# Raw-Bass kernel for four chained graph layers: five hand-synchronised engine programs, batches in pairs, hi/lo float32r operands

A Trainium2 kernel in raw Bass, reviewed for correctness before it was run.

## The reference

~~~python
import numpy as np
import jax
import jax.numpy as jnp
def _softmax(x, axis=-1):
    return jax.nn.softmax(x, axis=axis)
def _gelu(x):
    return jax.nn.gelu(x, approximate=True)
def _silu(x):
    return jax.nn.silu(x)
def _sigmoid(x):
    return jax.nn.sigmoid(x)
def _layernorm(x, axis=-1, eps=1e-05):
    m = jnp.mean(x, axis=axis, keepdims=True)
    v = jnp.var(x, axis=axis, keepdims=True)
    return (x - m) / jnp.sqrt(v + eps)
def _scatter_add(tgt, idx, src, axis=0):
    return tgt.at[idx].add(src)
def _segment_sum(src, seg, n):
    return jax.ops.segment_sum(src, seg, n)
kernel_name = 'mk_adj_resnorm_d4_adj_r2_f11c4b'
def setup_inputs(seed: int=0):
    np.random.seed(seed)
    _w = jnp.asarray
    def _rec_inputs():
        import jax
        import jax.numpy as jnp
        _gk = jax.random.key(seed)
        x = -0.003407 + 1.001 * jax.random.normal(jax.random.fold_in(_gk, 1), (8, 1024, 64), jnp.float32)
        _w = (1.0 + jnp.arange(1024, dtype=jnp.float32)) ** (-0.5)
        _w = _w / _w.mean()
        _pij = jnp.clip(0.00390625 * _w[:, None] * _w[None, :], 0.0, 1.0)
        _a = jax.random.uniform(jax.random.fold_in(_gk, 2), (8, 1024, 1024)) < _pij
        _a = jnp.logical_or(_a, jnp.swapaxes(_a, -1, -2))
        _a = jnp.logical_or(_a, jnp.eye(1024, dtype=bool))
        _af = _a.astype(jnp.float32)
        _af = _af * jax.random.uniform(jax.random.fold_in(_gk, 3), (8, 1024, 1024), jnp.float32, 0.05, 0.999994)
        adj = _af
        _nm = jnp.ones((8, 1024), dtype=bool)
        nodemask = jnp.where(_nm, 1.0, 0.0).astype(jnp.float32)
        return (x, adj, nodemask)
    x, adj, nodemask = _rec_inputs()
    def _L0_gnn_setup():
        import jax, jax.numpy as jnp
        import numpy as np
        B, N, H = (4, 256, 64)
        key = jax.random.key(seed)
        ks = jax.random.split(key, 11)
        s = 0.05
        return {'t': jnp.float32(0.5), 'h': jax.random.normal(ks[0], (B, N, H), dtype=jnp.float32), 'adjacency': jax.random.uniform(ks[1], (B, N, N), dtype=jnp.float32), 'W1': jax.random.normal(ks[2], (2 * H, H), dtype=jnp.float32) * s, 'b1': jax.random.normal(ks[3], (H,), dtype=jnp.float32) * s, 'W2': jax.random.normal(ks[4], (H, H), dtype=jnp.float32) * s, 'b2': jax.random.normal(ks[5], (H,), dtype=jnp.float32) * s, 'E1': jax.random.normal(ks[6], (2 * H, H), dtype=jnp.float32) * s, 'be1': jax.random.normal(ks[7], (H,), dtype=jnp.float32) * s, 'E2': jax.random.normal(ks[8], (H, 1), dtype=jnp.float32) * s, 'be2': jax.random.normal(ks[9], (1,), dtype=jnp.float32) * s}
    _L0_gnn_all = _L0_gnn_setup()
    _L0_gnn_in = {k: v for k, v in _L0_gnn_all.items() if k in ('t', 'W1', 'b1', 'W2', 'b2', 'E1', 'be1', 'E2', 'be2')}
    del _L0_gnn_all
    def _L1_gnn_setup():
        import jax, jax.numpy as jnp
        import numpy as np
        key = jax.random.key(seed)
        k1, k2, k3, k4 = jax.random.split(key, 4)
        B, N, F_in, F_out = (8, 2048, 64, 64)
        stdv = 1.0 / np.sqrt(F_out)
        inputs = jax.random.normal(k1, (B, N, F_in), dtype=jnp.float32)
        adj = jax.random.uniform(k2, (B, N, N), dtype=jnp.float32)
        weight = jax.random.uniform(k3, (F_in, F_out), minval=-stdv, maxval=stdv, dtype=jnp.float32)
        bias = jax.random.uniform(k4, (F_out,), minval=-stdv, maxval=stdv, dtype=jnp.float32)
        return {'input': inputs, 'adj': adj, 'weight': weight, 'bias': bias}
    _L1_gnn_all = _L1_gnn_setup()
    _L1_gnn_in = {k: v for k, v in _L1_gnn_all.items() if k in ('weight', 'bias')}
    del _L1_gnn_all
    def _L2_gnn_setup():
        import jax, jax.numpy as jnp
        import numpy as np
        NUM_LAYERS = 3
        IN_DIM, HID, LAT = (64, 128, 32)
        B, N = (32, 512)
        NORM_FACTOR = 1.0
        key = jax.random.key(seed)
        ks = jax.random.split(key, 8)
        x = jax.random.normal(ks[0], (B, N, IN_DIM), dtype=jnp.float32)
        adj = jax.random.uniform(ks[1], (B, N, N), dtype=jnp.float32)
        node_mask = jnp.ones((B, N, 1), dtype=jnp.float32)
        s_in = 1.0 / np.sqrt(IN_DIM)
        s_h = 1.0 / np.sqrt(HID)
        W_embed = jax.random.uniform(ks[2], (IN_DIM, HID), jnp.float32, -s_in, s_in)
        Wl = jax.random.uniform(ks[3], (NUM_LAYERS, HID, HID), jnp.float32, -s_h, s_h)
        bl = jax.random.uniform(ks[4], (NUM_LAYERS, HID), jnp.float32, -s_h, s_h)
        W_proj = jax.random.uniform(ks[5], (HID, 2 * LAT), jnp.float32, -s_h, s_h)
        b_proj = jax.random.uniform(ks[6], (2 * LAT,), jnp.float32, -s_h, s_h)
        return {'node_features': x, 'adjacency_matrix': adj, 'node_mask': node_mask, 'W_embed': W_embed, 'Wl': Wl, 'bl': bl, 'W_proj': W_proj, 'b_proj': b_proj}
    _L2_gnn_all = _L2_gnn_setup()
    _L2_gnn_in = {k: v for k, v in _L2_gnn_all.items() if k in ('W_embed', 'Wl', 'bl', 'W_proj', 'b_proj')}
    del _L2_gnn_all
    def _L3_gnn_setup():
        import jax, jax.numpy as jnp
        import numpy as np
        NORM = 1.0
        def _glorot(key, shape):
            fan_in, fan_out = shape
            lim = float(np.sqrt(6.0 / (fan_in + fan_out)))
            return jax.random.uniform(key, shape, jnp.float32, -lim, lim)
        def _gcn_layer(h, adj, W, b):
            msg = h @ W + b
            agg = jnp.einsum('bij,bjd->bid', adj, msg) / NORM
            return jax.nn.relu(agg)
        key = jax.random.key(seed)
        ks = jax.random.split(key, 12)
        B, N = (8, 1024)
        latent, hidden, out_dim = (64, 128, 64)
        inp = {'latent_features': jax.random.normal(ks[0], (B, N, latent), jnp.float32), 'adjacency_matrix': jax.random.uniform(ks[1], (B, N, N), jnp.float32), 'node_mask': jnp.ones((B, N, 1), jnp.float32), 'W0': _glorot(ks[2], (latent, hidden)), 'b0': jnp.zeros((hidden,), jnp.float32), 'W1': _glorot(ks[3], (hidden, hidden)), 'b1': jnp.zeros((hidden,), jnp.float32), 'W2': _glorot(ks[4], (hidden, hidden)), 'b2': jnp.zeros((hidden,), jnp.float32), 'Wout': _glorot(ks[5], (hidden, out_dim)), 'bout': jnp.zeros((out_dim,), jnp.float32)}
        return inp
    _L3_gnn_all = _L3_gnn_setup()
    _L3_gnn_in = {k: v for k, v in _L3_gnn_all.items() if k in ('W0', 'b0', 'W1', 'b1', 'W2', 'b2', 'Wout', 'bout')}
    del _L3_gnn_all
    return {'x': x, 'adj': adj, 'nodemask': nodemask, 'L0_gnn_t': _L0_gnn_in['t'], 'L0_gnn_W1': _L0_gnn_in['W1'], 'L0_gnn_b1': _L0_gnn_in['b1'], 'L0_gnn_W2': _L0_gnn_in['W2'], 'L0_gnn_b2': _L0_gnn_in['b2'], 'L0_gnn_E1': _L0_gnn_in['E1'], 'L0_gnn_be1': _L0_gnn_in['be1'], 'L0_gnn_E2': _L0_gnn_in['E2'], 'L0_gnn_be2': _L0_gnn_in['be2'], 'L1_gnn_weight': _L1_gnn_in['weight'], 'L1_gnn_bias': _L1_gnn_in['bias'], 'L2_gnn_W_embed': _L2_gnn_in['W_embed'], 'L2_gnn_Wl': _L2_gnn_in['Wl'], 'L2_gnn_bl': _L2_gnn_in['bl'], 'L2_gnn_W_proj': _L2_gnn_in['W_proj'], 'L2_gnn_b_proj': _L2_gnn_in['b_proj'], 'L3_gnn_W0': _L3_gnn_in['W0'], 'L3_gnn_b0': _L3_gnn_in['b0'], 'L3_gnn_W1': _L3_gnn_in['W1'], 'L3_gnn_b1': _L3_gnn_in['b1'], 'L3_gnn_W2': _L3_gnn_in['W2'], 'L3_gnn_b2': _L3_gnn_in['b2'], 'L3_gnn_Wout': _L3_gnn_in['Wout'], 'L3_gnn_bout': _L3_gnn_in['bout']}
def reference(x, adj, nodemask, L0_gnn_t, L0_gnn_W1, L0_gnn_b1, L0_gnn_W2, L0_gnn_b2, L0_gnn_E1, L0_gnn_be1, L0_gnn_E2, L0_gnn_be2, L1_gnn_weight, L1_gnn_bias, L2_gnn_W_embed, L2_gnn_Wl, L2_gnn_bl, L2_gnn_W_proj, L2_gnn_b_proj, L3_gnn_W0, L3_gnn_b0, L3_gnn_W1, L3_gnn_b1, L3_gnn_W2, L3_gnn_b2, L3_gnn_Wout, L3_gnn_bout):
    import jax
    import jax.numpy as jnp
    def _L0_gnn_ref(t, h, adjacency, W1, b1, W2, b2, E1, be1, E2, be2):
        import jax, jax.numpy as jnp
        import numpy as np
        B, N, H = (4, 256, 64)
        messages = jnp.einsum('bij,bjh->bih', adjacency, h)
        node_in = jnp.concatenate([h, messages], axis=-1)
        dh = jnp.tanh(node_in @ W1 + b1) @ W2 + b2
        hd = h.shape[-1]
        pi = h @ E1[:hd]
        pj = h @ E1[hd:]
        eh = jnp.tanh(pi[:, :, None, :] + pj[:, None, :, :] + be1)
        edge_updates = (eh @ E2)[..., 0] + be2[0]
        _ = adjacency + edge_updates
        return dh
    def _L1_gnn_ref(input, adj, weight, bias):
        import jax, jax.numpy as jnp
        import numpy as np
        support = jnp.einsum('bni,io->bno', input, weight)
        out = jnp.einsum('bnm,bmo->bno', adj, support)
        return out + bias
    def _L2_gnn_ref(node_features, adjacency_matrix, node_mask, W_embed, Wl, bl, W_proj, b_proj):
        import jax, jax.numpy as jnp
        import numpy as np
        NUM_LAYERS = 3
        IN_DIM, HID, LAT = (64, 128, 32)
        B, N = (32, 512)
        NORM_FACTOR = 1.0
        h = jnp.einsum('bni,ih->bnh', node_features, W_embed)
        for i in range(NUM_LAYERS):
            msg = jnp.einsum('bnh,hk->bnk', h, Wl[i]) + bl[i]
            agg = jnp.einsum('bnm,bmk->bnk', adjacency_matrix, msg) / NORM_FACTOR
            h = jax.nn.relu(agg)
        mean_logvar = jnp.einsum('bnh,hk->bnk', h, W_proj) + b_proj
        return mean_logvar * node_mask
    def _L3_gnn_ref(latent_features, adjacency_matrix, node_mask, W0, b0, W1, b1, W2, b2, Wout, bout):
        import jax, jax.numpy as jnp
        import numpy as np
        NORM = 1.0
        def _glorot(key, shape):
            fan_in, fan_out = shape
            lim = float(np.sqrt(6.0 / (fan_in + fan_out)))
            return jax.random.uniform(key, shape, jnp.float32, -lim, lim)
        def _gcn_layer(h, adj, W, b):
            msg = h @ W + b
            agg = jnp.einsum('bij,bjd->bid', adj, msg) / NORM
            return jax.nn.relu(agg)
        h = _gcn_layer(latent_features, adjacency_matrix, W0, b0)
        h = _gcn_layer(h, adjacency_matrix, W1, b1)
        h = _gcn_layer(h, adjacency_matrix, W2, b2)
        return (h @ Wout + bout) * node_mask
    x = _layernorm(x + _L0_gnn_ref(L0_gnn_t, x, adj, L0_gnn_W1, L0_gnn_b1, L0_gnn_W2, L0_gnn_b2, L0_gnn_E1, L0_gnn_be1, L0_gnn_E2, L0_gnn_be2), axis=-1)
    x = _layernorm(x + _L1_gnn_ref(x, adj, L1_gnn_weight, L1_gnn_bias), axis=-1)
    x = _layernorm(x + _L2_gnn_ref(x, adj, nodemask[..., None], L2_gnn_W_embed, L2_gnn_Wl, L2_gnn_bl, L2_gnn_W_proj, L2_gnn_b_proj), axis=-1)
    x = _layernorm(x + _L3_gnn_ref(x, adj, nodemask[..., None], L3_gnn_W0, L3_gnn_b0, L3_gnn_W1, L3_gnn_b1, L3_gnn_W2, L3_gnn_b2, L3_gnn_Wout, L3_gnn_bout), axis=-1)
    return x
_drawn_inputs = setup_inputs
def setup_inputs(seed=0):
    import zlib
    import numpy as np
    out = dict(_drawn_inputs(seed))
    spreads = {'L3_gnn_b0': (0.0, 0.1),
     'L3_gnn_b1': (0.0, 0.1),
     'L3_gnn_b2': (0.0, 0.8),
     'L3_gnn_bout': (0.0, 0.8)}
    factors = {}
    for name, (base, spread) in spreads.items():
        noise = np.random.default_rng([zlib.crc32(name.encode()), seed]).standard_normal(out[name].shape)
        drawn = base * np.exp(spread * noise) if base else spread * noise
        out[name] = jnp.asarray(drawn.astype(out[name].dtype))
    for name, factor in factors.items():
        out[name] = (out[name] * factor).astype(out[name].dtype)
    return out
~~~

## The kernel

A first version; none has passed the check yet.

The kernel runs four graph networks, each followed by residual and layernorm, over eight batches taken two at a time, so that one batch's matmuls cover the other's vector and scalar work. Most matmul operands are split into a rounded float32r part and a remainder, so that float32r products reach near-fp32 accuracy. The adjacency is loaded once per batch and kept on chip in both parts. The first layers of the encoder and decoder aggregate the 64-wide input first and add the bias through adjacency row sums. All ordering is by semaphores with counts computed from the pair index.

~~~python
from contextlib import ExitStack
import numpy as np
import concourse.bass as bass
from concourse import mybir
P = 128
B, N, D, HID = 8, 1024, 64, 128
CH = N // P
HALF = N // 2
HC = CH // 2
PAIRS = B // 2
SLOTS = CH // 2
EPS = 1e-5
F32 = mybir.dt.float32
F32R = mybir.dt.float32r
ALU = mybir.AluOpType
ACT = mybir.ActivationFunctionType
AX_X = mybir.AxisListType.X
WIDE = ["ones", "ident", "w1b", "w1a", "enc1", "enc2", "dec0", "dec1", "dec2"]
NARROW = ["w2", "gcn", "proj", "dout"]
COL = {n: i * P for i, n in enumerate(WIDE)}
COL |= {n: len(WIDE) * P + i * D for i, n in enumerate(NARROW)}
N_SPLIT = len(WIDE) * P + len(NARROW) * D
COL["enc0"] = N_SPLIT
N_W = N_SPLIT + P
COL["embedT"], COL["enc0w"] = N_SPLIT, N_SPLIT + P
N_STAGE = N_SPLIT + 2 * P
N_EXACT = 2 * P
BCOL = {"enc1": 0, "enc2": 128, "dec1": 256, "dec2": 384, "w2": 512, "gcn": 576, "proj": 640, "dout": 704,
        "tanh": 768, "enc0": 769, "dec0": 770}
N_BIAS = 771
FIRST_AT, SECOND_AT, XT_AT = 7, 22, 26
LN_OF = {0: 0, 1: 1, 4: 2, 7: 3}
LIFT_OF = {2: 0, 5: 1}
MSG_OF = {2: 0, 3: 1, 5: 2, 6: 3}
LIFT_W = {2: "enc0", 5: "dec0"}
MSG_W = {2: "enc1", 3: "enc2", 5: "dec1", 6: "dec2"}
NODE_W = {1: "gcn", 4: "proj", 7: "dout"}
NARROW_K = (0, 1, 2, 5)
ORDER = [(k, s) for k in range(8) for s in range(2)]
FILLS = []
for _k, _s in ORDER:
    FILLS.append((_k, _s, "agg"))
    if _k == 1:
        FILLS.append((_k, _s, "rowsum"))
    if _k in LIFT_OF:
        FILLS.append((_k, _s, "lift"))
def graph_networks(nc: bass.Bass, x, adj_t, mask, weights, biases, out):
    with ExitStack() as ctx:
        def sb(name, shape, dt=F32):
            return ctx.enter_context(nc.sbuf_tensor(name, shape, dt))
        def sem(name):
            return ctx.enter_context(nc.semaphore(name))
        def sems(name, n):
            return [sem(f"{name}{i}") for i in range(n)]
        a_hi = [sb(f"a_hi{s}", [P, CH, N], F32R) for s in range(2)]
        a_lo = [sb(f"a_lo{s}", [P, CH, N], F32R) for s in range(2)]
        raw = sb("raw", [P, CH, N])
        stat = [sb(f"stat{s}", [P, CH, 2 * HID], F32R) for s in range(2)]
        feat_hi = sb("feat_hi", [P, N], F32R)
        feat_lo = sb("feat_lo", [P, N], F32R)
        stacked = sb("stacked", [P, N], F32R)
        rows = [sb(f"rows{s}", [P, N]) for s in range(2)]
        work = sb("work", [P, N])
        xn = [sb(f"xn{s}", [P, CH, D]) for s in range(2)]
        x_in = sb("x_in", [P, CH, D])
        spare = sb("spare", [P, CH, D])
        mk = [sb(f"mk{s}", [P, CH]) for s in range(2)]
        w_hi = sb("w_hi", [P, N_W], F32R)
        w_lo = sb("w_lo", [P, N_W - N_EXACT], F32R)
        bias = sb("bias", [P, N_BIAS])
        ln_s = sb("ln_s", [P, CH])
        ln_q = sb("ln_q", [P, CH])
        ln_d = sb("ln_d", [P, CH])
        ln_r = sb("ln_r", [P, CH])
        eps = sb("eps", [P, 1])
        stage_w = raw[:, CH - 2:CH, :].rearrange("p c n -> p (c n)")
        y = work[:, 0:HALF].rearrange("p (c d) -> p c d", d=D)
        sq = work[:, HALF:N].rearrange("p (c d) -> p c d", d=D)
        agg = [ctx.enter_context(nc.psum_tensor(f"agg{s}", [P, N], F32)) for s in range(2)]
        den = [ctx.enter_context(nc.psum_tensor(f"den{s}", [P, N], F32)) for s in range(2)]
        w_loaded = sem("w_loaded")
        w_rounded = sem("w_rounded")
        w_product = sem("w_product")
        w_ready = sem("w_ready")
        bias_loaded = sem("bias_loaded")
        x_loaded = sem("x_loaded")
        mask_loaded = sems("mask_loaded", 2)
        raw_loaded = sems("raw_loaded", SLOTS)
        out_stored = sem("out_stored")
        a_freed = sems("a_freed", 2)
        a_hi_ready = sems("a_hi_ready", SLOTS)
        a_lo_ready = sems("a_lo_ready", SLOTS)
        rows_added = sem("rows_added")
        bias_masked = sem("bias_masked")
        xb_ready = sems("xb_ready", 2)
        agg_done = sems("agg_done", 2)
        xt_done = sems("xt_done", 2)
        pre_done = sems("pre_done", 2)
        node_done = sems("node_done", 2)
        rows_done = sems("rows_done", 2)
        lift_done = sems("lift_done", 2)
        msg_done = sems("msg_done", 2)
        xt_ready = sems("xt_ready", 2)
        tanh_done = sems("tanh_done", 2)
        tanh_rounded = sems("tanh_rounded", 2)
        tanh_split = sems("tanh_split", 2)
        feat_hi_ready = sem("feat_hi_ready")
        feat_lo_ready = sem("feat_lo_ready")
        rows_ready = sems("rows_ready", 2)
        lifted = sems("lifted", 2)
        msg_biased = sems("msg_biased", 2)
        stat_hi_ready = sems("stat_hi_ready", 2)
        stat_ready = sems("stat_ready", 2)
        y_masked = sem("y_masked")
        y_done = sems("y_done", 2)
        ln_sum = sem("ln_sum")
        ln_centered = sem("ln_centered")
        ln_squared = sem("ln_squared")
        ln_sqsum = sem("ln_sqsum")
        ln_std = sem("ln_std")
        ln_rstd = sem("ln_rstd")
        ln_scaled = sem("ln_scaled")
        def wait(eng, semaphore, value):
            if not (isinstance(value, int) and value == 0):
                eng.wait_ge(semaphore, value)
        def batch(s, u):
            return u * 2 + s
        def n_agg(k, h, u):
            return u * 16 + (2 * k + h + 1)
        def n_stat(k, h, u):
            return u * 16 + (2 * k + h + 1)
        def n_node(k, u):
            return u * 4 + (LN_OF[k] + 1)
        def n_half(h, u):
            return u * 2 + (h + 1)
        def n_lift(k, h, u):
            return u * 4 + (2 * LIFT_OF[k] + h + 1)
        def n_msg(k, h, u):
            return u * 8 + (2 * MSG_OF[k] + h + 1)
        def n_ln(k, s, u):
            return u * 8 + (2 * LN_OF[k] + s + 1)
        def n_fill(k, s, kind, h, u):
            return u * (2 * len(FILLS)) + (2 * FILLS.index((k, s, kind)) + h + 1)
        def cols(h):
            return slice(h * HALF, (h + 1) * HALF)
        def per_node(a):
            return a.unsqueeze(2).to_broadcast([P, CH, D])
        def per_feature(name):
            return bias[:, BCOL[name]:BCOL[name] + D].unsqueeze(1).to_broadcast([P, CH, D])
        def stat_hi(s, k, h):
            return stat[s][:, h * HC:(h + 1) * HC, 0:D if k in NARROW_K else HID]
        def stat_lo(s, k, h):
            w = D if k in NARROW_K else HID
            return stat[s][:, h * HC:(h + 1) * HC, w:2 * w]
        def half_of(a, h):
            return a[:, h * HC:(h + 1) * HC, :]
        def feat_read(eng, k, s, kind, h, u):
            if kind == "rowsum":
                wait(eng, rows_done[s], n_half(h, u))
            elif kind == "lift":
                wait(eng, msg_done[s], n_msg(k, h, u))
            elif k == 0:
                wait(eng, pre_done[s], n_half(h, u))
            elif k in LIFT_OF:
                wait(eng, lift_done[s], n_lift(k, h, u))
            elif k in MSG_OF:
                wait(eng, msg_done[s], n_msg(k, h, u))
            else:
                wait(eng, node_done[s], n_node(k, u))
        block = ctx.enter_context(nc.Block())
        @block.sync
        def _(sp):
            def load_raw(s, u, first=False):
                b = batch(s, u)
                if not first:
                    wait(sp, a_lo_ready[0], b)
                for j in range(SLOTS):
                    if not first:
                        wait(sp, rows_added, (b - 1) * (CH - 1) + (2 * j + 1))
                        if j > 0:
                            wait(sp, a_lo_ready[j], b)
                    elif j == SLOTS - 1:
                        sp.wait_ge(w_ready, 1)
                    sp.dma_start(raw[:, 2 * j:2 * j + 2, :], adj_t[b, :, 2 * j:2 * j + 2, :]).then_inc(raw_loaded[j], 16)
            def load_x(s, u, last_s=None, last_u=None):
                if last_s is not None:
                    wait(sp, xb_ready[last_s], last_u * 4 + 1)
                    wait(sp, stat_ready[last_s], n_stat(0, 1, last_u))
                sp.dma_start(x_in[:], x[batch(s, u)]).then_inc(x_loaded, 16)
            def load_mask(s, u):
                wait(sp, y_done[s], u * 4)
                sp.dma_start(mk[s][:], mask[batch(s, u)]).then_inc(mask_loaded[s], 16)
            def store(s, u):
                wait(sp, ln_scaled, n_ln(7, s, u))
                sp.dma_start(out[batch(s, u)], spare[:]).then_inc(out_stored, 16)
            sp.dma_start(stage_w[:, 0:N_STAGE], weights).then_inc(w_loaded, 16)
            load_x(0, 0)
            sp.dma_start(bias[:], biases).then_inc(bias_loaded, 16)
            load_raw(0, 0, first=True)
            load_mask(0, 0)
            load_mask(1, 0)
            load_x(1, 0, 0, 0)
            load_raw(1, 0)
            def pair(u, more):
                if more:
                    load_raw(0, u + 1)
                    load_x(0, u + 1, 1, u)
                store(0, u)
                if more:
                    load_mask(0, u + 1)
                    load_raw(1, u + 1)
                    load_x(1, u + 1, 0, u + 1)
                store(1, u)
                if more:
                    load_mask(1, u + 1)
            with sp.Fori(0, PAIRS - 1) as u:
                pair(u, True)
            pair(PAIRS - 1, False)
            sp.wait_ge(out_stored, 16 * B)
        @block.gpsimd
        def _(pool):
            def add_rows(s, u, j):
                b = batch(s, u)
                wait(pool, raw_loaded[j], (b + 1) * 16)
                at = b * (CH - 1) + 2 * j
                if j == 0:
                    wait(pool, lifted[s], u * 4)
                    nc.gpsimd.tensor_tensor(rows[s][:], raw[:, 0], raw[:, 1], ALU.add).then_inc(rows_added, 1)
                    return
                for c in range(2):
                    wait(pool, rows_added, at - 1 + c)
                    nc.gpsimd.tensor_tensor(rows[s][:], rows[s][:], raw[:, 2 * j + c], ALU.add).then_inc(rows_added, 1)
            def take_batch(s, u):
                j = SLOTS - 1
                for i in range(j):
                    add_rows(s, u, i)
                wait(pool, a_hi_ready[j], batch(s, u) + 1)
                nc.gpsimd.tensor_tensor(a_lo[s][:, 2 * j:2 * j + 2], raw[:, 2 * j:2 * j + 2],
                                        a_hi[s][:, 2 * j:2 * j + 2].bitcast(F32), ALU.subtract).then_inc(a_lo_ready[j], 1)
                add_rows(s, u, j)
            def residual0(s, u):
                wait(pool, x_loaded, (batch(s, u) + 1) * 16)
                wait(pool, y_done[s], u * 4)
                nc.gpsimd.tensor_tensor(xn[s][:], x_in[:], per_feature("w2"), ALU.add).then_inc(xb_ready[s], 1)
            def residual(s, u, k):
                if k > 0:
                    n = u * 4 + (2 * (LN_OF[k] - 1) + s + 1)
                    wait(pool, mask_loaded[s], (u + 1) * 16)
                    wait(pool, out_stored, u * 32)
                    wait(pool, xb_ready[1 - s], n_node(k, u) + s)
                    nc.gpsimd.tensor_tensor(spare[:], per_node(mk[s][:]), per_feature("proj" if k == 1 else "dout"),
                                            ALU.mult).then_inc(bias_masked, 1)
                    pool.wait_ge(bias_masked, n)
                wait(pool, stat_ready[s], n_stat(k + 1, 1, u))
                term = per_feature("gcn") if k == 0 else spare[:]
                nc.gpsimd.tensor_tensor(xn[s][:], xn[s][:], term, ALU.add).then_inc(xb_ready[s], 1)
            pool.wait_ge(bias_loaded, 16)
            residual0(0, 0)
            take_batch(0, 0)
            residual0(1, 0)
            take_batch(1, 0)
            def pair(u, more):
                for k in (0, 1, 4):
                    for s in range(2):
                        residual(s, u, k)
                if more:
                    for s in range(2):
                        take_batch(s, u + 1)
                        residual0(s, u + 1)
            with pool.Fori(0, PAIRS - 1) as u:
                pair(u, True)
            pair(PAIRS - 1, False)
        @block.scalar
        def _(act):
            def split_adj(s, u, freed):
                b = batch(s, u)
                for j in range(SLOTS):
                    wait(act, raw_loaded[j], (b + 1) * 16)
                    if freed is not None:
                        if j < SLOTS - 1:
                            wait(act, a_freed[s], freed * (SLOTS - 1) + (j + 1))
                        else:
                            wait(act, agg_done[s], n_agg(7, 1, freed))
                    nc.scalar.activation(a_hi[s][:, 2 * j:2 * j + 2], raw[:, 2 * j:2 * j + 2], ACT.Copy).then_inc(a_hi_ready[j], 1)
            def round_x(s, u, last):
                wait(act, x_loaded, (batch(s, u) + 1) * 16)
                if last is not None:
                    wait(act, agg_done[s], n_agg(7, 1, last))
                for h in range(2):
                    nc.scalar.activation(stat_hi(s, 0, h), half_of(x_in, h), ACT.Copy).then_inc(stat_hi_ready[s], 1)
            def fill(k, s, kind, u):
                at = FILLS.index((k, s, kind))
                for h in range(2):
                    if at:
                        feat_read(act, *FILLS[at - 1], h, u)
                    else:
                        wait(act, node_done[1], u * 4)
                    if kind == "agg":
                        wait(act, agg_done[s], n_agg(k, h, u))
                        source, fn = agg[s][:, cols(h)], (ACT.Copy if k in NARROW_K else ACT.Relu)
                    elif kind == "lift":
                        wait(act, lifted[s], n_lift(k, h, u))
                        source, fn = work[:, cols(h)], ACT.Relu
                    else:
                        wait(act, rows_added, (batch(s, u) + 1) * (CH - 1))
                        source, fn = rows[s][:, cols(h)], ACT.Copy
                    nc.scalar.activation(feat_hi[:, cols(h)], source, fn).then_inc(feat_hi_ready, 1)
            def norm(k, s, u):
                i = n_ln(k, s, u)
                wait(act, ln_centered, i)
                nc.scalar.activation(sq, y, ACT.Square).then_inc(ln_squared, 1)
                wait(act, ln_sqsum, i)
                nc.scalar.activation(ln_d[:], ln_q[:], ACT.Sqrt, bias=eps[:, 0:1], scale=1.0 / D).then_inc(ln_std, 1)
                if k < 7:
                    wait(act, ln_scaled, i)
                    for h in range(2):
                        nc.scalar.activation(stat_hi(s, k + 1, h), half_of(xn[s], h), ACT.Copy).then_inc(stat_hi_ready[s], 1)
            def round_msg(k, s, u):
                for h in range(2):
                    wait(act, msg_biased[s], n_msg(k, h, u))
                    nc.scalar.activation(stat_hi(s, k + 1, h), work[:, cols(h)].rearrange("p (c n) -> p c n", n=HID),
                                         ACT.Copy).then_inc(stat_hi_ready[s], 1)
            def finish(k, s, u):
                if k == 0:
                    wait(act, node_done[1 - s], (u * 4) if s == 0 else n_node(0, u))
                    wait(act, xt_done[s], u + 1)
                    nc.scalar.activation(stacked[:], den[s][:], ACT.Copy).then_inc(xt_ready[s], 1)
                fill(k, s, "agg", u)
                if k == 0:
                    wait(act, ln_scaled, u * 8 + s)
                    for h in range(2):
                        wait(act, pre_done[s], n_half(h, u))
                        nc.scalar.activation(work[:, cols(h)], den[s][:, cols(h)], ACT.Tanh,
                                             bias=bias[:, BCOL["tanh"]:BCOL["tanh"] + 1]).then_inc(tanh_done[s], 1)
                if k == 1:
                    fill(k, s, "rowsum", u)
                    for h in range(2):
                        wait(act, rows_done[s], n_half(h, u))
                        nc.scalar.activation(rows[s][:, cols(h)], agg[s][:, cols(h)], ACT.Copy).then_inc(rows_ready[s], 1)
                if k in LIFT_OF:
                    fill(k, s, "lift", u)
                if k in MSG_OF:
                    round_msg(k, s, u)
                if k in LN_OF:
                    norm(k, s, u)
            act.wait_ge(w_rounded, 1)
            round_x(0, 0, None)
            split_adj(0, 0, None)
            act.wait_ge(bias_loaded, 16)
            round_x(1, 0, None)
            split_adj(1, 0, None)
            def pair(u, more):
                for k, s in ORDER:
                    finish(k, s, u)
                    if more and k == 7:
                        round_x(s, u + 1, u)
                        split_adj(s, u + 1, u)
            with act.Fori(0, PAIRS - 1) as u:
                pair(u, True)
            pair(PAIRS - 1, False)
        @block.vector
        def _(dve):
            def split_adj(s, u):
                b = batch(s, u)
                for j in range(SLOTS - 1):
                    wait(dve, a_hi_ready[j], b + 1)
                    nc.vector.tensor_tensor(a_lo[s][:, 2 * j:2 * j + 2], raw[:, 2 * j:2 * j + 2],
                                            a_hi[s][:, 2 * j:2 * j + 2].bitcast(F32), ALU.subtract).then_inc(a_lo_ready[j], 1)
            def split_stat(s, u, k, source):
                for h in range(2):
                    wait(dve, stat_hi_ready[s], n_stat(k, h, u))
                    nc.vector.tensor_tensor(stat_lo(s, k, h), source(h), stat_hi(s, k, h).bitcast(F32),
                                            ALU.subtract).then_inc(stat_ready[s], 1)
            def fill(k, s, kind, u):
                for h in range(2):
                    wait(dve, feat_hi_ready, n_fill(k, s, kind, h, u))
                    hi, lo = feat_hi[:, cols(h)].bitcast(F32), feat_lo[:, cols(h)]
                    if kind == "agg" and k not in NARROW_K:
                        ins = nc.vector.scalar_tensor_tensor(out=lo, in0=agg[s][:, cols(h)], scalar=0.0, in1=hi,
                                                             op0=ALU.max, op1=ALU.subtract)
                    elif kind == "lift":
                        ins = nc.vector.scalar_tensor_tensor(out=lo, in0=work[:, cols(h)], scalar=0.0, in1=hi,
                                                             op0=ALU.max, op1=ALU.subtract)
                    else:
                        source = agg[s] if kind == "agg" else rows[s]
                        ins = nc.vector.tensor_tensor(lo, source[:, cols(h)], hi, ALU.subtract)
                    ins.then_inc(feat_lo_ready, 1)
            def add_row_bias(k, s, u):
                for h in range(2):
                    if k == 2:
                        wait(dve, rows_ready[s], n_half(h, u))
                    wait(dve, lift_done[s], n_lift(k, h, u))
                    b = BCOL[LIFT_W[k]]
                    nc.vector.scalar_tensor_tensor(out=work[:, cols(h)], in0=rows[s][:, cols(h)], scalar=bias[:, b:b + 1],
                                                   in1=den[s][:, cols(h)], op0=ALU.mult, op1=ALU.add).then_inc(lifted[s], 1)
            def add_msg_bias(k, s, u):
                source = agg[s] if k in LIFT_OF else den[s]
                b = BCOL[MSG_W[k]]
                b_all = bias[:, b:b + HID].unsqueeze(1).to_broadcast([P, HC, HID])
                for h in range(2):
                    wait(dve, msg_done[s], n_msg(k, h, u))
                    nc.vector.tensor_tensor(work[:, cols(h)].rearrange("p (c n) -> p c n", n=HID),
                                            source[:, cols(h)].rearrange("p (c n) -> p c n", n=HID),
                                            b_all, ALU.add).then_inc(msg_biased[s], 1)
                split_stat(s, u, k + 1, lambda h: work[:, cols(h)].rearrange("p (c n) -> p c n", n=HID))
            def norm(k, s, u):
                i = n_ln(k, s, u)
                source = (agg if k == 0 else den)[s][:, 0:HALF].rearrange("p (c d) -> p c d", d=D)
                wait(dve, node_done[s], n_node(k, u))
                if k < 4:
                    wait(dve, xb_ready[s], n_node(k, u))
                    nc.vector.tensor_tensor(y, source, xn[s][:], ALU.add).then_inc(y_done[s], 1)
                else:
                    wait(dve, mask_loaded[s], (u + 1) * 16)
                    nc.vector.tensor_tensor(y, source, per_node(mk[s][:]), ALU.mult).then_inc(y_masked, 1)
                    wait(dve, y_masked, u * 4 + (2 * (LN_OF[k] - 2) + s + 1))
                    wait(dve, xb_ready[s], n_node(k, u))
                    nc.vector.tensor_tensor(y, y, xn[s][:], ALU.add).then_inc(y_done[s], 1)
                wait(dve, y_done[s], n_node(k, u))
                nc.vector.tensor_reduce(ln_s[:], y, AX_X, ALU.add).then_inc(ln_sum, 1)
                wait(dve, ln_sum, i)
                nc.vector.scalar_tensor_tensor(out=y, in0=per_node(ln_s[:]), scalar=-1.0 / D, in1=y,
                                               op0=ALU.mult, op1=ALU.add).then_inc(ln_centered, 1)
                wait(dve, ln_squared, i)
                nc.vector.tensor_reduce(ln_q[:], sq, AX_X, ALU.add).then_inc(ln_sqsum, 1)
                wait(dve, ln_std, i)
                nc.vector.reciprocal(ln_r[:], ln_d[:]).then_inc(ln_rstd, 1)
                wait(dve, ln_rstd, i)
                if k < 7:
                    nc.vector.tensor_tensor(xn[s][:], y, per_node(ln_r[:]), ALU.mult).then_inc(ln_scaled, 1)
                    wait(dve, ln_scaled, i)
                    split_stat(s, u, k + 1, lambda h: half_of(xn[s], h))
                else:
                    wait(dve, out_stored, batch(s, u) * 16)
                    for r in range(2):
                        wait(dve, xb_ready[r], n_node(7, u))
                    nc.vector.tensor_tensor(spare[:], y, per_node(ln_r[:]), ALU.mult).then_inc(ln_scaled, 1)
            def finish(k, s, u):
                fill(k, s, "agg", u)
                if k == 0:
                    for h in range(2):
                        wait(dve, tanh_done[s], n_half(h, u))
                        nc.vector.tensor_copy(stacked[:, cols(h)], work[:, cols(h)]).then_inc(tanh_rounded[s], 1)
                    for h in range(2):
                        wait(dve, tanh_rounded[s], n_half(h, u))
                        nc.vector.tensor_tensor(stacked[D:P, cols(h)], work[D:P, cols(h)],
                                                stacked[D:P, cols(h)].bitcast(F32), ALU.subtract).then_inc(tanh_split[s], 1)
                if k == 1:
                    fill(k, s, "rowsum", u)
                if k in LIFT_OF:
                    add_row_bias(k, s, u)
                    fill(k, s, "lift", u)
                if k in MSG_OF:
                    add_msg_bias(k, s, u)
                if k in LN_OF:
                    norm(k, s, u)
            nc.vector.memset(eps[:], EPS)
            dve.wait_ge(w_loaded, 16)
            nc.vector.tensor_copy(w_hi[:, 0:N_SPLIT], stage_w[:, 0:N_SPLIT]).then_inc(w_rounded, 1)
            dve.wait_ge(w_rounded, 1)
            nc.vector.tensor_tensor(w_lo[:, 0:N_SPLIT - N_EXACT], stage_w[:, N_EXACT:N_SPLIT],
                                    w_hi[:, N_EXACT:N_SPLIT].bitcast(F32), ALU.subtract)
            dve.wait_ge(w_product, 1)
            nc.vector.tensor_copy(w_hi[:, N_SPLIT:N_W], den[0][:, 0:P]).then_inc(w_rounded, 1)
            dve.wait_ge(w_rounded, 2)
            nc.vector.tensor_tensor(w_lo[:, N_SPLIT - N_EXACT:N_W - N_EXACT], den[0][:, 0:P], w_hi[:, N_SPLIT:N_W].bitcast(F32),
                                    ALU.subtract).then_inc(w_ready, 1)
            dve.wait_ge(x_loaded, 16)
            split_stat(0, 0, 0, lambda h: half_of(x_in, h))
            split_adj(0, 0)
            dve.wait_ge(x_loaded, 32)
            split_stat(1, 0, 0, lambda h: half_of(x_in, h))
            split_adj(1, 0)
            def pair(u, more):
                for k, s in ORDER:
                    finish(k, s, u)
                    if more and k == 7:
                        split_stat(s, u + 1, 0, lambda h: half_of(x_in, h))
                        split_adj(s, u + 1)
            with dve.Fori(0, PAIRS - 1) as u:
                pair(u, True)
            pair(PAIRS - 1, False)
        @block.tensor
        def _(pe):
            def w(part, name, width=P):
                at = COL[name] - (N_EXACT if part is w_lo else 0)
                return part[:, at:at + width]
            def feature_layer(target, terms, h, done):
                for i, (wt, src) in enumerate(terms):
                    ins = nc.tensor.matmul(target[:, cols(h)], wt, src[:, cols(h)], start=(i == 0), stop=(i == len(terms) - 1))
                ins.then_inc(done, 1)
            def node_layer(target, name, width, h, done=None):
                for c in range(h * HC, (h + 1) * HC):
                    at = slice(c * P, (c + 1) * P)
                    for i, (a, b) in enumerate([(feat_hi, w_hi), (feat_lo, w_hi), (feat_hi, w_lo)]):
                        ins = nc.tensor.matmul(target[:, c * width:(c + 1) * width], a[:, at], w(b, name, width),
                                               start=(i == 0), stop=(i == 2))
                if done is not None:
                    ins.then_inc(done, 1)
            def first_dense(k, s, u):
                def filled(h):
                    wait(pe, feat_lo_ready, n_fill(k, s, "agg", h, u))
                if k == 0:
                    wait(pe, xt_ready[s], u + 1)
                    for h in range(2):
                        filled(h)
                        feature_layer(den[s], [(w(w_hi, "w1b"), feat_hi), (w(w_hi, "w1b"), feat_lo), (w(w_lo, "w1b"), feat_hi),
                                               (w(w_hi, "w1a"), stacked), (w(w_lo, "w1a"), stacked)], h, pre_done[s])
                elif k in LIFT_OF:
                    n = LIFT_W[k]
                    for h in range(2):
                        filled(h)
                        feature_layer(den[s], [(w(w_hi, n), feat_hi), (w(w_hi, n), feat_lo), (w(w_lo, n), feat_hi)], h, lift_done[s])
                elif k in MSG_OF:
                    for h in range(2):
                        filled(h)
                        node_layer(den[s], MSG_W[k], HID, h, msg_done[s])
                else:
                    for h in range(2):
                        filled(h)
                        node_layer(den[s], NODE_W[k], D, h, node_done[s] if h else None)
            def second_dense(k, s, u):
                if k == 0:
                    for h in range(2):
                        wait(pe, tanh_split[s], n_half(h, u))
                        for c in range(h * HC, (h + 1) * HC):
                            for i, part in enumerate((w_hi, w_lo)):
                                ins = nc.tensor.matmul(agg[s][:, c * D:(c + 1) * D], stacked[:, c * P:(c + 1) * P],
                                                       w(part, "w2", D), start=(i == 0), stop=(i == 1))
                    ins.then_inc(node_done[s], 1)
                elif k == 1:
                    for h in range(2):
                        wait(pe, feat_lo_ready, n_fill(k, s, "rowsum", h, u))
                        feature_layer(agg[s], [(w(w_hi, "ones"), feat_hi), (w(w_hi, "ones"), feat_lo)], h, rows_done[s])
                elif k in LIFT_OF:
                    for h in range(2):
                        wait(pe, feat_lo_ready, n_fill(k, s, "lift", h, u))
                        node_layer(agg[s], MSG_W[k], HID, h, msg_done[s])
            def transpose_x(s, u):
                wait(pe, y_done[s], u * 4)
                for c in range(CH):
                    ins = nc.tensor.matmul(den[s][:, c * P:(c + 1) * P], stat[s][:, c, 0:P], w(w_hi, "ident"), start=True, stop=True)
                ins.then_inc(xt_done[s], 1)
            def aggregate(k, s, u, start, stop):
                if k in NARROW_K:
                    terms = [(a_hi, slice(0, P)), (a_lo, slice(0, P))]
                else:
                    terms = [(a_hi, slice(0, P)), (a_hi, slice(P, 2 * P)), (a_lo, slice(0, P))]
                last = len(terms) - 1
                if k == 0:
                    steps = [(c, i, h) for c in range(CH) for i in range(len(terms)) for h in range(2)]
                else:
                    steps = [(c, i, h) for h in range(2) for c in range(CH) for i in range(len(terms))]
                for n, (c, i, h) in list(enumerate(steps))[start:stop]:
                    if n == 0 or (c == HC and i == 0 and h == 0):
                        wait(pe, stat_ready[s], n_stat(k, c // HC, u))
                    if k == 2 and c == 0 and i == 0:
                        wait(pe, rows_ready[s], n_half(h, u))
                    if k == 0 and c % 2 == 0 and i == 0 and h == 0:
                        wait(pe, a_lo_ready[c // 2], batch(s, u) + 1)
                    src, at = terms[i]
                    ins = nc.tensor.matmul(agg[s][:, cols(h)], stat[s][:, c, at], src[s][:, c, cols(h)],
                                           start=(c == 0 and i == 0), stop=(c == CH - 1 and i == last))
                    if c == CH - 1 and i == last:
                        ins.then_inc(agg_done[s], 1)
                    elif k == 7 and h == 1 and c % 2 == 1 and i == last:
                        ins.then_inc(a_freed[s], 1)
            def stage(k, s, u, k0, s0, u0):
                aggregate(k, s, u, 0, FIRST_AT)
                first_dense(k0, s0, u0)
                aggregate(k, s, u, FIRST_AT, SECOND_AT)
                second_dense(k0, s0, u0)
                aggregate(k, s, u, SECOND_AT, XT_AT)
                if k == 0:
                    transpose_x(s, u)
                aggregate(k, s, u, XT_AT, None)
            pe.wait_ge(w_loaded, 16)
            nc.tensor.matmul(den[0][:, 0:P], stage_w[:, COL["embedT"]:COL["embedT"] + P],
                             stage_w[:, COL["enc0w"]:COL["enc0w"] + P], start=True, stop=True).then_inc(w_product, 1)
            pe.wait_ge(w_ready, 1)
            aggregate(0, 0, 0, 0, XT_AT)
            transpose_x(0, 0)
            aggregate(0, 0, 0, XT_AT, None)
            def pair(u, more):
                for (k0, s0), (k, s) in zip(ORDER, ORDER[1:]):
                    stage(k, s, u, k0, s0, u)
                if more:
                    stage(0, 0, u + 1, 7, 1, u)
                else:
                    first_dense(7, 1, u)
            with pe.Fori(0, PAIRS - 1) as u:
                pair(u, True)
            pair(PAIRS - 1, False)
def kernel(**inputs):
    import concourse.bacc as bacc
    from concourse.bass_utils import run_bass_kernel_spmd
    a = {k: np.asarray(v) for k, v in inputs.items()}
    def nodes(v):
        return np.ascontiguousarray(v.reshape(B, CH, P, -1).transpose(0, 2, 1, 3))
    def twice(v):
        return np.concatenate([v, v], axis=0)
    w1 = a["L0_gnn_W1"]
    parts = {
        "ones": np.ones((P, P), np.float32), "ident": np.eye(P, dtype=np.float32),
        "w1b": np.tile(w1[D:], (2, 2)), "w1a": np.tile(w1[:D], (2, 2)),
        "enc1": a["L2_gnn_Wl"][1], "enc2": a["L2_gnn_Wl"][2],
        "dec0": twice(a["L3_gnn_W0"]), "dec1": a["L3_gnn_W1"], "dec2": a["L3_gnn_W2"],
        "w2": twice(a["L0_gnn_W2"]), "gcn": twice(a["L1_gnn_weight"]),
        "proj": a["L2_gnn_W_proj"], "dout": a["L3_gnn_Wout"],
    }
    embed = a["L2_gnn_W_embed"].T
    weights = np.concatenate([parts[n] for n in WIDE + NARROW] + [embed, embed, a["L2_gnn_Wl"][0]], axis=1)
    along = [a["L2_gnn_bl"][1], a["L2_gnn_bl"][2], a["L3_gnn_b1"], a["L3_gnn_b2"],
             a["L0_gnn_b2"], a["L1_gnn_bias"], a["L2_gnn_b_proj"], a["L3_gnn_bout"]]
    down = [np.tile(a["L0_gnn_b1"], 2), a["L2_gnn_bl"][0], a["L3_gnn_b0"]]
    biases = np.concatenate([np.tile(np.concatenate(along), (P, 1)), np.stack(down, axis=1)], axis=1)
    arrays = {
        "x": nodes(a["x"]),
        "adj_t": nodes(a["adj"].transpose(0, 2, 1)),
        "mask": np.ascontiguousarray(a["nodemask"].reshape(B, CH, P).transpose(0, 2, 1)),
        "weights": np.ascontiguousarray(weights),
        "biases": np.ascontiguousarray(biases),
    }
    nc = bacc.Bacc("TRN2", target_bir_lowering=False, num_devices=1, dynamic_dma_scratch_size=1024)
    aps = {n: nc.dram_tensor(n, v.shape, mybir.dt.from_np(v.dtype), kind="ExternalInput").ap() for n, v in arrays.items()}
    out = nc.dram_tensor("out", (B, P, CH, D), F32, kind="ExternalOutput").ap()
    graph_networks(nc, aps["x"], aps["adj_t"], aps["mask"], aps["weights"], aps["biases"], out)
    r = run_bass_kernel_spmd(nc, [arrays], core_ids=[0])
    return np.ascontiguousarray(r.results[0]["out"].transpose(0, 2, 1, 3)).reshape(B, N, D)
~~~

## The check

The check is the build for the chip, then a run in the instruction-level simulator with its race detector on. The run must end, and the outputs must be finite and agree with the reference within bounds. The ways it can end:

A. it passes
B. a data race: two accesses to the same memory (SBUF, PSUM or DRAM) that nothing orders, a PSUM bank conflict among them
C. a semaphore race: a wait that different increments can meet, or an increment or clear that is not ordered with a wait and can change what the wait sees
D. deadlock or hang: instructions wait on each other for ever, whether the build finds the cycle, the simulator stops, or the run times out
E. NaN or inf turns up in an output or on the way
F. wrong values: finite, but they differ from the reference by more than the check allows
G. a read of memory that was never written or still holds another tile's data, or an access out of bounds
H. the build refuses the kernel: no space, an operand or instruction that the hardware rules do not allow, or a check of the builder such as low-precision accumulation
I. the chip stops the program with an error

## The review, before the run

**Space.** The SBUF tensors sum to 227,536 bytes per partition: 131,072 for `a_hi`/`a_lo`, 32,768 for `raw`, 16,384 for `stat`, and the rest small. The Trainium skill's SBUF page gives 224 KiB, which is 229,376 bytes. With `dynamic_dma_scratch_size=1024`, about 800 bytes remain. This fits, but with little room for constants or padding. PSUM is exactly eight banks. There are 71 named semaphores.

**raw.** The staged weights occupy slot 3 (1664 of 2048 columns). Its first adjacency load waits for `w_ready`, which follows PE's product and both DVE reads. Later loads wait for `a_lo_ready[j]` and `rows_added` at `(b-1)*7 + 2j+1`. Pool adds 1+2+2+2 = 7 per batch, so the counts agree.

**a_hi, a_lo.** `a_freed` rises at chunks 1, 3 and 5 of the `h == 1` pass of layer 7, three per pair. Slot 3 uses `agg_done` instead. DVE and Pool write `a_lo` only after `a_hi_ready`, so they inherit ACT's wait.

**feat_hi, feat_lo.** FILLS has 22 entries, 44 increments per pair. ACT overwrites a half only after `feat_read` shows that PE consumed the previous fill. DVE's read of that half is implied, since PE waited for `feat_lo_ready`.

**work.** It serves tanh, lift, message, `y` and `sq`.
- Tanh waits for `ln_scaled >= u*8+s`, so the previous norm is finished.
- Message writes wait for `msg_done` per half, after both lift readers.
- DVE moves past a message only after `stat_hi_ready`, so ACT has read it.

**stacked.** The transposed x is replaced by tanh only after `pre_done` for that half. The other batch takes the buffer after `node_done[1 - s]`.

**PSUM.** Halves are separate banks, and ACT then DVE read a half in turn.
- The layer-0 and rowsum results return to `agg[s]` after both fill readers.
- `aggregate` for `k == 2` waits for `rows_ready` per half.
- `transpose_x` waits for `y_done`, so the layer-7 result has left `den[s]`.
- Column groups sharing a bank run one after another, so a later start flag clears only finished groups.
- Interleaved dense layers always have the other `s`.

**spare, xn, mk, x_in.** Pool writes `spare` after `out_stored >= u*32` and the other batch's residual. DVE writes it for output after both `xb_ready` counts reach `n_node(7, u)` and the previous store has landed. `x_in` is reloaded only after Pool and both split engines have read it. No DMA semaphore has two transfers in flight or a waiter left behind when its next transfer starts.

**Deadlock.** The tight place is the pair boundary. `first_dense(7,1,u)` sits behind seven steps of the next batch's aggregation. Those steps need only slot 0 and half 0 of `stat[0]`, both produced before ACT and DVE enter `finish(7,1)`. SP issues `store(0,u)` before `load_raw(1,u+1)`, so `norm(7,1)` can pass its `out_stored` wait. Pool's `residual0` needs `x_loaded` and `y_done`. No cycle found.

**Same-engine hazards.** DVE and Pool read-after-write pairs have waits, among them `y_done`, `ln_sum`, `ln_rstd`, `tanh_rounded`, `bias_masked`, `rows_added`. The first `w_lo` write has no increment, but later DVE work signals `w_ready`.

**Values.** Duplicated 64-row weights match the hi|lo stacking. The `enc0` product equals `W_embed @ Wl[0]`, and rowsum times bias equals aggregating the bias. Weight columns total 1664 and bias columns 771, as the constants say. Wide layers drop only the lo×lo term. The variance is computed after centring. No unwritten region is read.

**Least trust.** The builder is the weakest point: the small SBUF margin, register-valued waits and DRAM indices inside five separate `Fori` loops, and Pool writing float32r. None of these is settled by the code alone.

Chances: A 66%, B 8%, C 2%, D 4%, E 1%, F 5%, G 1%, H 12%, I 1%.

Forecast: A

## The result

The version passed the check.

## Why

The build, the simulator and the race detector accepted the version. No variant was run, so the slips below are reasoned from the code and marked "not run".

**Space.** The tensors sum to 227,536 bytes per partition out of 229,376, and `dynamic_dma_scratch_size=1024` leaves a little under 1 KiB if it is charged per partition. With the 16 KiB descriptor scratch that the Trainium skill's SBUF page gives, the same tensors would need 243,920 bytes and would not fit (not run).

**Staged weights in raw.** `stage_w` is chunks 6 and 7 of `raw`, which is slot 3. The first adjacency load of that slot stops at `sp.wait_ge(w_ready, 1)`. PE's product and every DVE read of the stage come before that increment. Without the line, the DMA could overwrite weights before they had been read (not run).

**feat_hi and feat_lo.** One pair of buffers serves 22 fills of two halves, 44 increments per pair, which matches `2 * len(FILLS)`. Before each half of every fill but a pair's first, which waits for `node_done[1]`, ACT calls `feat_read(act, *FILLS[at - 1], h, u)`. The row-sum fill depends on it most: its only other wait is `rows_added`, which may already be met. Without the wait on the preceding fill's `node_done`, ACT could overwrite `feat_hi` before PE's node layer had read it (not run).

**stat and the transpose.** `transpose_x` reads all eight chunks of `stat[s]` but waits only for `y_done`. The second half is covered by `aggregate`. For `k == 0` there are four steps per chunk, so the wait at `c == HC` falls on step 16, and `XT_AT` is 26. With `XT_AT` between 1 and 16, the opening `transpose_x(0, 0)` would read chunks 4 to 7 ahead of step 16's wait, and what orders them after DVE's write would be the step-0 wait for `a_lo_ready[0]`, which DVE signals after both halves of `split_stat`; inside `stage` the slice up to `SECOND_AT` already carries step 16 (not run). Rewriting `stat[s]` is safe. `round_x` waits for `n_agg(7, 1, last)`, and the other writers follow `node_done` or `msg_done`, which PE signals after its reads.

**Pair boundary.** In PE's order, `stage(0, 0, u + 1, 7, 1, u)` runs seven aggregation steps and then `first_dense(7, 1, u)`. In DVE's and ACT's order, the next batch's split stands after `finish(7, 0, u)` and before `finish(7, 1, u)`. So the seven steps find their operands. Had DVE split only after `finish(7, 1, u)`, PE would wait for `stat_ready[0]` ahead of the dense layer. DVE's norm, ahead of the split, would wait for `node_done[1]` from that layer: a deadlock (not run).

**PSUM.** `cols(0)` and `cols(1)` are separate banks. In an aggregate fill ACT reads a half, increments `feat_hi_ready`, and only then does DVE read it. Aggregation interleaved with dense layers always targets the other `s`. Column groups that share a bank finish one at a time, so the start flag of a later group does not affect an unfinished sum; the skill's PSUM page says such a flag clears bits over the bank but not data.

**DMA counts.** Each transfer on a semaphore starts after its predecessor has landed and its waiters have passed. `raw` reloads wait for `a_lo_ready[j]` and `rows_added`, seven per batch.

**Numbers.** Narrow layers stack hi and lo against duplicated weights. Wide layers drop only lo×lo. Variance is taken after centring.

**Not settled.** The pass shows neither the error margin nor which waits are strictly needed. Several look implied by others, such as `rows_ready` before the `k == 2` aggregation.

## On a chip

A simulator pass leaves open how the chip rounds to float32r when ACT and DVE write the hi parts, and whether the small SBUF margin holds under the real runtime; nothing shown settles either. The skill's ScalarE page gives the shipped sqrt table a very loose error budget, with 58 ULP the largest measured on part of its range, so the layernorm error should be compared on hardware.

## The review in hindsight

The forecast was right. The deciding step was the pair boundary: the review saw that PE puts seven steps of the next batch ahead of `first_dense(7,1,u)`, and that those steps need only data produced before ACT and DVE enter `finish(7,1)`. The seven row additions per batch and the 44 fill increments were also counted correctly.

Some buffers were left out, `rows` and `stat` among them. `stat` is written by ACT and DVE for every layer and read by PE in two ways, yet it has no line of its own. `transpose_x` reads its second half with no wait there, and the wait on step 16 covers it because the slices ahead of the transpose run past that step; for the opening `transpose_x(0, 0)` that rests on `XT_AT`, and the step-0 wait for `a_lo_ready[0]` covers the half as well. This was the check most worth adding.

One reason was also stronger than the code needs. The review credits the place of `store(0,u)` before `load_raw(1,u+1)` with letting `norm(7,1)` proceed. That load waits only on the splits and row sums of batch `(0, u+1)`, which do not need `norm(7,1)`, so the opposite order would delay the norm rather than block it.

The place given the least trust, the builder with its tight SBUF total and register-valued waits, held.

## What to carry to other kernels

When matmuls of one batch are slotted between the steps of another, write down each engine's order at the loop boundary and check that nothing ahead of a dense layer needs work that stands behind that layer's consumer. Where a read has no wait of its own, find the earlier wait on the same engine that covers it, and count which step carries it; a slicing constant can be what makes it safe. For a scratch buffer shared by many fills, check the fill whose other waits may long since be met, since the handover wait may be all that protects it.
